# A change to a kernel

A Trainium2 kernel in raw Bass. Each change is traced through the code before it is run; then its result is given, and at the end why.

## The inputs

The reference program's inputs, by name, type and shape:

~~~text
x: float32 [16, 256, 256]
ctx_2048: float32 [16, 256, 512]
mask_BxS2_if0: int32 [16, 256]
mask_BxS2_fk1: float32 [16, 256]
g_xattn: float32 [2]
g_ffn: float32 [2]
L0_xattn_W_in: float32 [256, 256]
L0_xattn_b_in: float32 [256]
L0_xattn_g_res: float32 [256]
L0_xattn_g_init: float32 [512]
L0_ffn_cn_w1: float32 [256, 256]
L0_ffn_cn_b1: float32 [256]
L0_ffn_cn_w2: float32 [256, 128]
L0_ffn_cn_b2: float32 [128]
L0_ffn_cn_w3: float32 [128, 64]
L0_ffn_cn_b3: float32 [64]
L0_ffn_cn_w4: float32 [64, 1]
L0_ffn_cn_b4: float32 [1]
L0_ffn_gc_w1: float32 [256, 128]
L0_ffn_gc_b1: float32 [128]
L0_ffn_gc_w2: float32 [128, 64]
L0_ffn_gc_b2: float32 [64]
L0_ffn_gc_w3: float32 [64, 1]
L0_ffn_gc_b3: float32 [1]
L0_ffn_adaptive_range: float32 [1]
L1_xattn_W_src: float32 [512, 512]
L1_xattn_b_src: float32 [512]
L1_xattn_W_tgt: float32 [256, 256]
L1_xattn_b_tgt: float32 [256]
L1_xattn_W_out: float32 [256, 512]
L1_xattn_b_out: float32 [256]
L1_ffn_U1: float32 [256, 64]
L1_ffn_V1: float32 [64, 1024]
L1_ffn_b1: float32 [1024]
L1_ffn_U2: float32 [1024, 64]
L1_ffn_V2: float32 [64, 256]
L1_ffn_b2: float32 [256]
~~~

## The kernel

This version passes the check below. Parts that the changes do not touch are left out, as marked.

~~~python
import math
from contextlib import ExitStack
import numpy as np
# ... lines 4 to 9 stand in the diff
ACT = mybir.ActivationFunctionType
P = 128
B, S, D, DC = 16, 256, 256, 512
TILES = B * S // P
TS = S // P
DK = D // P
FK = DC // P
GROUP = 512
GT = GROUP // P
NG = B * S // GROUP
HEADS, HD = 8, 32
QH = 4
F = 1024
RANK = 64
CYCLES = 3
ITEMS = 4 * CYCLES
LN_EPS = 1e-5
RMS_EPS = 1e-5
# ... lines 28 to 33 stand in the diff
        return
    eng.wait_ge(sem, count)
def need_alone(eng, sem, count, passed):
    if isinstance(count, int):
        return need(eng, sem, count)
    eng.wait_ge(sem, count)
    eng.sem_inc(passed, 1)
def over_pairs(eng, n, body):
    body(0, 0)
    body(1, 1)
    with eng.Fori(1, n // 2 - 1) as i:
        body(2 * i, 0)
        body(2 * i + 1, 1)
    body(n - 2, 0)
    body(n - 1, 1)
def beyond(b, n):
    return isinstance(b, int) and b >= n
def is_last(b, n):
    return isinstance(b, int) and b == n - 1
def is_first(b):
    return isinstance(b, int) and b == 0
def build(nc, x, ctx_in, lens, mask, g_xattn, g_ffn, w_in, b_in, g_res, g_init,
# ... lines 56 to 59 left out
    ctx_dram = ctx_in.rearrange("b (k p) d -> b p k d", p=P)
    out_dram = out.rearrange("(n c) (k p) d -> n p c k d", c=GROUP // S, p=P)
    with ExitStack() as whole:
        def sb(name, shape, dt=F32, stack=whole):
            return stack.enter_context(nc.sbuf_tensor(name, shape, dt))
        def sem(name):
            return whole.enter_context(nc.semaphore(name))
        bank = [whole.enter_context(nc.psum_tensor(f"bank{i}", [P, 512], F32)) for i in range(8)]
        x_sb = sb("x_sb", [P, TILES, D])
        mu = sb("mu", [P, TILES])
# ... lines 70 to 77 stand in the diff
        sgn = sb("sgn", [P, 1])
        gates = sb("gates", [P, 4])
# ... lines 80 to 90 stand in the diff
        cw1 = sb("cw1", [P, DK, D])
# ... lines 92 to 109 left out
        k_one = sb("k_one", [P, 1])
# ... lines 111 to 119 stand in the diff
        v1_sb = sb("v1_sb", [P, F // P // 2, P])
# ... lines 121 to 124 left out
        n_mv = [sb(f"n_mv{s}", [P, TS, 2]) for s in range(2)]
# ... lines 126 to 131 stand in the diff
            boundT = sb("boundT", [P, TS, B], F32, st)
# ... lines 133 to 136 left out
            a_ctx = [sb(f"a_ctx{s}", [P, TS, DC], F32, st) for s in range(2)]
            a_junk = [[sb(f"a_junk{s}{k}", [P, DC], F32, st) for k in range(TS)] for s in range(2)]
# ... lines 139 to 145 left out
            a_u = [sb(f"a_u{s}", [P, TS, D], F32, st) for s in range(2)]
# ... lines 147 to 152 stand in the diff
            b_h2 = [sb(f"b_h2{g}", [P, GROUP], F32, st) for g in range(4)]
# ... lines 154 to 166 left out
        with ExitStack() as st:
            c_ctx = [sb(f"c_ctx{s}", [P, TS, DC], F32, st) for s in range(2)]
# ... lines 169 to 178 stand in the diff
            c_p = [sb(f"c_p{h}", [P, TS, QH, S], F32, st) for h in range(2)]
            c_pT = [sb(f"c_pT{h}", [P, QH, TS * S], F32, st) for h in range(2)]
            c_mx = [sb(f"c_mx{h}", [P, TS, QH], F32, st) for h in range(2)]
            c_nmx = [sb(f"c_nmx{h}", [P, TS, QH], F32, st) for h in range(2)]
            c_sum = [sb(f"c_sum{h}", [P, TS, QH], F32, st) for h in range(2)]
            c_inv = [sb(f"c_inv{h}", [P, TS, QH], F32, st) for h in range(2)]
# ... lines 185 to 190 left out
        s_lens, s_wa, s_wb, s_wc, s_wd = (sem(n) for n in ("lens_in", "weights_a_in", "weights_b_in",
                                                           "weights_c_in", "weights_d_in"))
        s_zero, s_const, s_vconst = sem("ident_zeroed"), sem("pool_consts"), sem("dve_consts")
        s_bchain, s_boundT_ps, s_boundT = sem("bound_chain"), sem("boundT_in_psum"), sem("boundT_copied")
        s_hit, s_cnt, s_end, s_patch = (sem("hits_ready"), sem("hit_counts_in_psum"), sem("ends_ready"),
                                        sem("patches_ready"))
        s_winT_ps, s_winT = sem("w_inT_in_psum"), sem("w_inT_ready")
        s_wT_ps, s_wT = sem("weightT_in_psum"), sem("weightT_copied")
        s_gate, s_scaled = sem("gates_ready"), sem("weights_scaled")
        s_passed = sem("waits_passed")
        s_x_in = sem("x_in")
        a_ctx_in = [sem(f"a_ctx_in{s}") for s in range(2)]
        a_bn, a_stat, a_ssqd, a_pre, a_scale = (sem("a_" + n) for n in (
            "bn_stats", "moments_ready", "square_sums_ready", "scale_chain", "scales_ready"))
        a_xs_ok, a_xsT_ps, a_xsT_ok, a_u_ok = (sem("a_" + n) for n in (
            "xs_ready", "xsT_in_psum", "xsT_copied", "u_ready"))
        a_z_ok, a_e_ok, a_mT_ok, a_out_ps, a_xb, a_x1 = (sem("a_" + n) for n in (
            "lag_ready", "decay_ready", "mix_ready", "out_in_psum", "bias_added", "x_updated"))
        a_nbn, a_nstat, a_npre, a_next = (sem("a_" + n) for n in (
            "next_bn", "next_moments", "next_chain", "next_stats_ready"))
        b_xn_ok, b_xT_ps, b_o_ok = sem("b_xn_ready"), sem("b_xnT_in_psum"), sem("b_state_ready")
        b_ps = [sem(f"b_layer{i}_in_psum") for i in range(1, 5)]
        b_ok = [sem(f"b_layer{i}_ready") for i in range(1, 5)]
        b_gps, b_gok, b_kbok = sem("b_global_in_psum"), sem("b_global_ready"), sem("b_offset_ready")
        b_mid, b_upd = sem("b_update_chain"), sem("b_cycle_done")
        b_back, b_x2 = sem("b_result_in_psum"), sem("b_x_updated")
        b_nbn, b_nstat, b_npre, b_next = (sem("b_" + n) for n in (
            "next_bn", "next_moments", "next_chain", "next_stats_ready"))
        c_ctx_in = [sem(f"c_ctx_in{s}") for s in range(2)]
        c_xn_ok, c_ctxT_ps, c_ctxT_ok, c_xnT_ps, c_xnT_ok = (sem("c_" + n) for n in (
# ... lines 221 to 226 stand in the diff
        c_pT_ps, c_pT_act, c_pT_dve, c_up_ps, c_up_ok, c_out_ps, c_xb, c_x3 = (sem("c_" + n) for n in (
            "probsT_in_psum", "even_probsT_copied", "odd_probsT_copied", "update_in_psum",
            "update_copied", "out_in_psum", "bias_added", "x_updated"))
        c_nbn, c_nstat, c_npre, c_next = (sem("c_" + n) for n in (
            "next_bn", "next_moments", "next_chain", "next_stats_ready"))
        d_xn_ok, d_xT_ps, d_xT_ok, d_p_ps, d_p_ok, d_h_ps, d_h_ok = (sem("d_" + n) for n in (
            "xn_ready", "xnT_in_psum", "xnT_copied", "lowrank_in_psum", "lowrank_copied",
            "hidden_in_psum", "hidden_ready"))
        d_q_ps, d_q_ok, d_y_ps, d_y_ok, d_xb, d_stored = (sem("d_" + n) for n in (
# ... lines 236 to 241 left out
        loads_a = [
            (win_raw[:], w_in.rearrange("(c p) e -> p c e", p=P)),
            (gres_col[:], column(g_res)), (ginit_b[:], row_on_all(g_init[0:D])),
# ... lines 245 to 248 left out
        loads_c = [
# ... lines 250 to 256 left out
        loads_b = [
# ... lines 258 to 267 left out
        loads_d = [
# ... lines 269 to 274 left out
        weight_turns = ([(wsrc_raw, o, f, wsrcT) for f in range(FK) for o in range(FK)]
                        + [(wtgt_raw, o, f, wtgtT) for f in range(DK) for o in range(DK)]
                        + [(wout_raw, o, f, woutT) for f in range(2 * DK) for o in range(DK)])
        WT_BANKS = len(weight_turns) // 4
        def scores_free(eng, b, hg):
            n = QH // 2 * (2 * b + hg)
            need(eng, c_pT_act, n)
            need(eng, c_pT_dve, n)
        block = whole.enter_context(nc.Block())
# ... lines 284 to 295 stand in the diff
                sp.dma_start(a_ctx[s][:], ctx_dram[b]).then_inc(a_ctx_in[s], 16)
            over_pairs(sp, B, stream_a)
            need(sp, b_nstat, NG)
# ... lines 299 to 305 stand in the diff
                             .rearrange("p (c k) d -> p c k d", k=TS)).then_inc(d_stored, 16)
            over_pairs(sp, NG, store)
            sp.wait_ge(d_stored, 16 * NG)
        @block.gpsimd
        def _(pool):
            nc.gpsimd.memset(ident[:], 0.0).then_inc(s_zero, 1)
            pool.wait_ge(s_zero, 1)
            nc.gpsimd.affine_select(out=ident[:], in_=ident[:], compare_op=ALU.not_equal, fill=1.0,
                                    base=0, pattern=[[-1, P]], channel_multiplier=1).then_inc(s_const, 1)
            nc.gpsimd.iota(iota_row[:], pattern=[[1, S]], base=0, channel_multiplier=0,
# ... lines 316 to 350 left out
            def body_a(b, s):
                if not beyond(b + 2, B):
                    scales_a(b + 2, s)
                if not is_first(b):
                    next_stats(b - 1, 1 - s, TS, n_mv[1 - s], n_tmp[1 - s], a_nstat, a_npre, a_next, b)
                if not is_last(b, B):
                    bias_a(b + 1)
            over_pairs(pool, B, body_a)
# ... lines 359 to 363 left out
            def bias_c(b):
                need(pool, c_xn_ok, b + 1)
# ... lines 366 to 377 stand in the diff
                need(pool, d_xn_ok, n + 1)
                xb = x_sb[:, bass.ds(GT * n, GT), :]
                nc.gpsimd.tensor_tensor(xb, xb, b2_b[:].unsqueeze(1).to_broadcast([P, GT, D]),
                                        ALU.add).then_inc(d_xb, 1)
# ... lines 382 to 400 stand in the diff
            for c in range(DK):
                op = nc.scalar.activation(winT[:, c, :], bank[6][:, c * D:(c + 1) * D], ACT.Copy,
                                          scale=gres_col[:, c:c + 1])
            op.then_inc(s_winT, 1)
            def decays_a(b, s):
                need(act, a_ctx_in[s], 8 * (b - s) + 16)
                need(act, a_scale, b - 1)
                for k in range(TS):
                    op = nc.scalar.activation(a_junk[s][k][:], a_ctx[s][:, k, :], ACT.Square,
# ... lines 410 to 414 left out
            def turned_a(b, s):
                need(act, a_xsT_ps, b + 1)
                need(act, a_out_ps, b - 1)
                nc.scalar.copy(a_xsT[s][:].rearrange("p c t -> p (c t)"), bank[s][:]).then_inc(a_xsT_ok, 1)
            def body_a(b, s):
                if not beyond(b + 2, B):
                    decays_a(b + 2, s)
                if not is_last(b, B):
                    turned_a(b + 1, 1 - s)
            decays_a(0, 0)
# ... lines 425 to 436 stand in the diff
                if not 0 <= m < ITEMS:
# ... lines 438 to 451 left out
            def global_b(step, half):
                act.wait_ge(b_gps, 3 * half + step + 1)
                if step == 0:
# ... lines 455 to 461 left out
            with act.Fori(0, 2) as half:
# ... lines 463 to 470 left out
                for m in range(ITEMS + 3):
# ... lines 472 to 475 left out
                    layer_b(2, half, m - 1)
# ... lines 477 to 488 stand in the diff
                nc.scalar.copy(c_xnT[s][:].rearrange("p c t -> p (c t)"), bank[5][:]).then_inc(c_xnT_ok, 1)
            def exps_c(b, hg, tc):
                n = 2 * b + hg
                need(act, c_s_ok, TS * n + tc + 1)
                need(act, c_pT_ps, QH * (n - 1))
                for j in range(QH):
# ... lines 495 to 498 left out
            def probsT_c(b, hg):
                n = 2 * b + hg
                for j in range(0, QH, 2):
                    need(act, c_pT_ps, QH * n + j + 1)
                    need(act, c_up_ps, n - 1)
                    nc.scalar.copy(c_pT[hg][:, j, :], bank[j][:]).then_inc(c_pT_act, 1)
            def update_c(b, s, hg):
                need(act, c_up_ps, 2 * b + hg + 1)
                need(act, c_out_ps, b - 1)
                nc.scalar.copy(c_upT[s][:, hg, :], bank[6][:, hg * S:(hg + 1) * S]).then_inc(c_up_ok, 1)
            def body_c(b, s):
                last, first = is_last(b, B), is_first(b)
                exps_c(b, 0, 0)
                exps_c(b, 0, 1)
# ... lines 513 to 529 stand in the diff
            act.wait_ge(c_nstat, B)
            act.wait_ge(s_wd, 16 * len(loads_d))
            def xnT_d(n, s):
                need(act, d_xT_ps, n + 1)
                need(act, d_p_ps, n - 1)
                for c in range(DK):
                    op = nc.scalar.copy(d_xnT[s][:, c, :], bank[4 + c][:])
# ... lines 537 to 553 left out
            over_pairs(act, NG, body_d)
        @block.tensor
        def _(pe):
            mm = nc.tensor.matmul
            pe.wait_ge(s_const, 5)
            pe.wait_ge(s_bchain, 4)
            for k in range(TS):
                op = nc.tensor.transpose(bank[0][:, k * B:(k + 1) * B], bound[:, k * P:(k + 1) * P],
                                         ident[0:B, 0:B])
            op.then_inc(s_boundT_ps, 1)
            def count(b, s):
                need(pe, s_hit, b + 1)
                need(pe, s_end, b - 1)
                for k in range(TS):
# ... lines 568 to 573 stand in the diff
                    op = nc.tensor.transpose(bank[6][:, c * D + o * P:c * D + (o + 1) * P],
                                             win_raw[:, o, c * P:(c + 1) * P], ident[:])
# ... lines 576 to 578 left out
            def turn_a(b, s):
                need(pe, a_xs_ok, b + 1)
                need(pe, a_xsT_ok, b - 1)
                for c in range(DK):
                    for k in range(TS):
                        op = nc.tensor.transpose(bank[s][:, c * S + k * P:c * S + (k + 1) * P],
                                                 a_xs[s][:, k, c * P:(c + 1) * P], ident[:])
                op.then_inc(a_xsT_ps, 1)
            def mix_a(b, s):
# ... lines 588 to 591 left out
                for k in range(TS):
                    dst = bank[2 + s][:, k * D:(k + 1) * D]
                    for c in range(DK):
                        mm(dst, a_xsT[s][:, c, k * P:(k + 1) * P], winT[:, c, :], start=c == 0, stop=False)
                    for q in range(TS):
                        op = mm(dst, a_mT[s][:, q, k * P:(k + 1) * P], a_u[s][:, q, :],
                                start=False, stop=q == TS - 1)
                op.then_inc(a_out_ps, 1)
            def body_a(b, s):
                if not is_last(b, B):
                    turn_a(b + 1, 1 - s)
# ... lines 603 to 616 stand in the diff
            pe.wait_ge(a_x1, B)
            def layer_b(layer, half, m):
# ... lines 619 to 622 left out
                if layer == 1:
# ... lines 624 to 627 left out
                    for h in range(DK):
                        for c in range(DK):
                            op = mm((lo, hi)[h][:], cw1[:, c, h * P:(h + 1) * P], b_o[g][:, c, :],
# ... lines 631 to 665 left out
            with pe.Fori(0, 2) as half:
                for g in range(4):
                    pe.wait_ge(b_xn_ok, 4 * half + g + 1)
                    pe.wait_ge(b_x2, 4 * half + g + 1)
                    for c in range(DK):
                        for k in range(GT):
                            op = nc.tensor.transpose(bank[2 * g + c][:, k * P:(k + 1) * P],
                                                     b_xn[g][:, k, c * P:(c + 1) * P], ident[:])
                    op.then_inc(b_xT_ps, 1)
                for m in range(ITEMS + 3):
# ... lines 676 to 683 left out
                    if m >= ITEMS:
# ... lines 685 to 700 stand in the diff
                    for f in range(FK):
# ... lines 702 to 710 stand in the diff
                                                 c_xn[s][:, k, c * P:(c + 1) * P], ident[:])
                op.then_inc(c_xnT_ps, 1)
            def v_c(b, s):
                need(pe, c_k_ok, b + 1)
                for k in range(TS):
                    for f in range(FK):
                        op = mm(bank[4][:, k * D:(k + 1) * D], c_ctxT[s][:, f, k * P:(k + 1) * P],
                                wsrcT[:, f, D:2 * D], start=f == 0, stop=f == FK - 1)
                op.then_inc(c_v_ps, 1)
            def q_c(b, s):
                need(pe, c_xnT_ok, b + 1)
                for m in range(DK):
                    for c in range(DK):
                        op = mm(bank[5][:, m * S:(m + 1) * S], wtgtT[:, c, m * P:(m + 1) * P],
# ... lines 725 to 739 stand in the diff
                n = 2 * b + hg + 2
                need(pe, c_s_ok, TS * (min(n, 2 * B) if isinstance(n, int) else n))
                for j in range(QH):
                    for q in range(TS):
                        for tc in range(TS):
                            op = nc.tensor.transpose(
                                bank[j][:, q * S + tc * P:q * S + (tc + 1) * P],
                                c_p[hg][:, tc, j, q * P:(q + 1) * P], ident[:])
                    op.then_inc(c_pT_ps, 1)
            def update_c(b, s, hg):
                scores_free(pe, b, hg + 1)
                need(pe, c_v_ok, b + 1)
                need(pe, c_up_ok, 2 * b + hg)
                for q in range(TS):
                    for j in range(QH):
                        h = QH * hg + j
                        op = mm(bank[6][j * HD:(j + 1) * HD, hg * S:(hg + 1) * S],
                                c_v[s][:, q, h * HD:(h + 1) * HD], c_pT[hg][:, j, q * S:(q + 1) * S],
                                start=q == 0, stop=q == TS - 1)
                op.then_inc(c_up_ps, 1)
            def out_c(b, s):
                need(pe, c_up_ok, 2 * b + 2)
                need(pe, c_x3, b)
                for k in range(TS):
                    for f in range(2 * DK):
                        src = c_xnT[s][:, f, :] if f < DK else c_upT[s][:, f - DK, :]
                        op = mm(bank[7][:, k * D:(k + 1) * D], src[:, k * P:(k + 1) * P], woutT[:, f, :],
                                start=f == 0, stop=f == 2 * DK - 1)
# ... lines 768 to 799 stand in the diff
            out_c(B - 1, 1)
            pe.wait_ge(s_wd, 16 * len(loads_d))
            pe.wait_ge(c_x3, B)
            def xnT_d(n, s):
                need(pe, d_xn_ok, n + 1)
                need(pe, d_p_ok, n)
                for c in range(DK):
                    for k in range(GT):
                        op = nc.tensor.transpose(bank[4 + c][:, k * P:(k + 1) * P],
                                                 d_xn[s][:, k, c * P:(c + 1) * P], ident[:])
                op.then_inc(d_xT_ps, 1)
            def lowrank_d(n, s):
                need(pe, d_xT_ok, n + 1)
                for c in range(DK):
                    op = mm(bank[4][:], u1_sb[:, c, :], d_xnT[s][:, c, :], start=c == 0, stop=c == DK - 1)
                op.then_inc(d_p_ps, 1)
            def hidden_d(n, s, j):
                need(pe, d_p_ok, n + 1)
                need(pe, d_h_ok, 4 * n + j - 1)
                for e in range(2):
                    rows = slice(e * RANK, (e + 1) * RANK)
# ... lines 821 to 838 left out
            def body_d(n, s):
                first, last = is_first(n), is_last(n, NG)
# ... lines 841 to 862 left out
        def _(dve):
            v = nc.vector
            v.memset(ones_row[:], 1.0).then_inc(s_bchain, 1)
# ... lines 866 to 872 left out
            v.tensor_tensor_scan(bound[:], ones_row[:], lens_f[:], -1.0, ALU.mult, ALU.add).then_inc(s_bchain, 1)
# ... lines 874 to 899 left out
            dve.wait_ge(s_wa, 16 * len(loads_a))
            dve.wait_ge(s_gate, 1)
            v.tensor_scalar(ginit_b[:], ginit_b[:], math.exp(LOGP), None, ALU.mult).then_inc(s_scaled, 1)
            v.tensor_scalar(bin_b[:], bin_b[:], gates[:, 0:1], None, ALU.mult).then_inc(s_scaled, 1)
# ... lines 904 to 955 left out
            def body_a(b, s):
                if not beyond(b + 2, B):
                    moments_a(b + 2, s)
                if not is_first(b):
                    finish_a(b - 1, 1 - s)
                if not is_last(b, B):
# ... lines 962 to 966 left out
            over_pairs(dve, B, body_a)
            finish_a(B - 1, 1)
            dve.wait_ge(s_wb, 16 * len(loads_b))
# ... lines 970 to 973 left out
            v.tensor_scalar(k_tt[:], arange[:], sgn[:], 0.3, ALU.mult, ALU.mult).then_inc(s_vconst, 1)
# ... lines 975 to 980 stand in the diff
                g, n = m % 4, ITEMS * half + m
# ... lines 982 to 991 left out
                v.tensor_tensor(b_o[g][:, 1, :], b_o[g][:, 1, :], b_t1[m % 2][:], ALU.subtract).then_inc(b_upd, 1)
            def rows(t, count):
# ... lines 994 to 1001 left out
            with dve.Fori(0, 2) as half:
# ... lines 1003 to 1017 left out
                for g in range(4):
                    n = 4 * half + g
                    need_alone(dve, b_x2, 4 + n + 1, s_passed)
                    for k in range(GT):
                        op = v.bn_stats(b_st[g][:, k, :], rows(GT * n + k, 1))
                    op.then_inc(b_nbn, 1)
                for g in range(4):
                    n = 4 * half + g
                    need_alone(dve, b_nbn, n + 1, s_passed)
                    need_alone(dve, b_next, 2 * (n + 1), s_passed)
# ... lines 1028 to 1031 left out
            dve.wait_ge(s_wc, 16 * len(loads_c))
            def xn_c(b, s):
                need(dve, c_xnT_ps, b - 1)
                for k in range(TS):
                    op = v.tensor_scalar(c_xn[s][:, k, :], x_sb[:, bass.ds(TS * b + k, 1), :].rearrange("p o d -> p (o d)"),
                                         mu[:, bass.ds(TS * b + k, 1)], rstd[:, bass.ds(TS * b + k, 1)],
                                         ALU.subtract, ALU.mult)
                op.then_inc(c_xn_ok, 1)
# ... lines 1040 to 1047 stand in the diff
                                                ALU.add, ALU.mult)
# ... lines 1049 to 1060 stand in the diff
                n = 2 * b + hg
                need(dve, c_neg_ok, b + 1)
                need(dve, c_p_ok, TS * (n - 1))
                need_alone(dve, c_s_ps, n + 1, s_passed)
                for tc in range(TS):
                    for j in range(QH):
# ... lines 1067 to 1073 left out
            def normalise_c(b, hg):
# ... lines 1075 to 1078 left out
                for tc in range(TS):
                    for j in range(QH):
# ... lines 1081 to 1083 left out
            def probsT_c(b, hg):
                n = 2 * b + hg
                for j in range(1, QH, 2):
                    need(dve, c_pT_ps, QH * n + j + 1)
                    need(dve, c_up_ps, n - 1)
                    v.tensor_copy(c_pT[hg][:, j, :], bank[j][:]).then_inc(c_pT_dve, 1)
            def finish_c(b, s):
# ... lines 1091 to 1093 left out
                v.scalar_tensor_tensor(xb, bank[7][:], gates[:, 2:3], xb, ALU.mult, ALU.add).then_inc(c_x3, 1)
# ... lines 1095 to 1122 stand in the diff
            dve.wait_ge(c_next, 2 * B)
            def xn_d(n, s):
                need(dve, d_xT_ps, n - 1)
                for k in range(GT):
                    t = bass.ds(GT * n + k, 1)
                    op = v.tensor_scalar(d_xn[s][:, k, :], x_sb[:, t, :].rearrange("p o d -> p (o d)"),
                                         mu[:, t], rstd[:, t], ALU.subtract, ALU.mult)
# ... lines 1130 to 1143 left out
            def body_d(n, s):
                first, last = is_first(n), is_last(n, NG)
# ... lines 1146 to 1180 left out
~~~

## The check

Each version is built for the chip and then run in the instruction-level simulator with its race detector on. The run must end, and the outputs must be finite and agree with the reference within bounds. A version can fail by a data race, a semaphore race, a deadlock, NaN or inf, wrong values, a read of memory that it has not written, or a refusal by the build. The simulator fills memory that was never written with NaN and refuses most reads of bytes that still belong to an earlier tile.

## Change 1, to the kernel above

~~~diff
--- before.py
+++ after.py
@@ -4,6 +4,7 @@
 import concourse.bass as bass
 from concourse import mybir
 F32 = mybir.dt.float32
+F32R = mybir.dt.float32r
 I32 = mybir.dt.int32
 BF16 = mybir.dt.bfloat16
 ALU = mybir.AluOpType
@@ -28,6 +29,9 @@
 LOGP = -0.001
 DT = -math.log(-math.expm1(LOGP))
 SCALE = 1.0 / math.sqrt(HD)
+PARTS = 4
+Q_LO, Q_HI, K_HI, K_LO = range(PARTS)
+STACK_DMAS = 3 * QH
 MASKED = -1e30
 def need(eng, sem, count):
     if isinstance(count, int) and count <= 0:
@@ -70,8 +74,6 @@
         rstd = sb("rstd", [P, TILES])
         ident = sb("ident", [P, P])
         ones_bf = sb("ones_bf", [P, P], BF16)
-        ones_row = sb("ones_row", [B, S])
-        iota_row = sb("iota_row", [P, S])
         q1_col = sb("q1_col", [P, TS])
         lag_floor = sb("lag_floor", [P, TS])
         neg_half = sb("neg_half", [P, 2 * TS])
@@ -80,11 +82,7 @@
         gates_raw = sb("gates_raw", [P, 4])
         mask_b = sb("mask_b", [P, B, S])
         mask_col = sb("mask_col", [P, B, TS])
-        patches_b = sb("patches_b", [P, B, S])
-        winT = sb("winT", [P, DK, D])
         gres_col = sb("gres_col", [P, DK])
-        ginit_b = sb("ginit_b", [P, D])
-        bin_b = sb("bin_b", [P, D])
         bout_b = sb("bout_b", [P, D])
         b2_b = sb("b2_b", [P, D])
         bv_b = sb("bv_b", [P, D])
@@ -111,9 +109,6 @@
         wsrcT = sb("wsrcT", [P, FK, 2 * D])
         wtgtT = sb("wtgtT", [P, DK, D])
         woutT = sb("woutT", [P, 2 * DK, D])
-        wsrc_raw = sb("wsrc_raw", [P, FK, DC])
-        wtgt_raw = sb("wtgt_raw", [P, DK, D])
-        wout_raw = sb("wout_raw", [P, DK, 2 * D])
         bk_col = sb("bk_col", [P, DK])
         bq_col = sb("bq_col", [P, DK])
         u1_sb = sb("u1_sb", [P, DK, 2 * RANK])
@@ -126,6 +121,11 @@
         n_tmp = [sb(f"n_tmp{s}", [P, TS]) for s in range(2)]
         with ExitStack() as st:
             lens_i = sb("lens_i", [B, S], I32, st)
+            ones_row = sb("ones_row", [B, S], F32, st)
+            iota_row = sb("iota_row", [P, S], F32, st)
+            winT = sb("winT", [P, DK, D], F32, st)
+            ginit_b = sb("ginit_b", [P, D], F32, st)
+            bin_b = sb("bin_b", [P, D], F32, st)
             lens_f = sb("lens_f", [B, S], F32, st)
             bound = sb("bound", [B, S], F32, st)
             wrap = sb("wrap", [B, S], F32, st)
@@ -147,6 +147,10 @@
             a_z = [sb(f"a_z{s}", [P, TS, S], F32, st) for s in range(2)]
             a_e = [sb(f"a_e{s}", [P, TS, S], F32, st) for s in range(2)]
             a_mT = [sb(f"a_mT{s}", [P, TS, S], F32, st) for s in range(2)]
+            patches_b = sb("patches_b", [P, B, S], F32, st)
+            wsrc_raw = sb("wsrc_raw", [P, FK, DC], F32, st)
+            wtgt_raw = sb("wtgt_raw", [P, DK, D], F32, st)
+            wout_raw = sb("wout_raw", [P, DK, 2 * D], F32, st)
         with ExitStack() as st:
             b_o = [sb(f"b_o{g}", [P, DK, GROUP], F32, st) for g in range(4)]
             b_h1 = [sb(f"b_h1{g}", [P, DK, GROUP], F32, st) for g in range(4)]
@@ -169,10 +173,11 @@
             c_ctxT = [sb(f"c_ctxT{s}", [P, FK, S], F32, st) for s in range(2)]
             c_xn = [sb(f"c_xn{s}", [P, TS, D], F32, st) for s in range(2)]
             c_xnT = [sb(f"c_xnT{s}", [P, DK, S], F32, st) for s in range(2)]
-            c_kT = [sb(f"c_kT{s}", [P, DK, S], F32, st) for s in range(2)]
-            c_qT = [sb(f"c_qT{s}", [P, DK, S], F32, st) for s in range(2)]
+            c_kT = sb("c_kT", [P, DK, S], F32, st)
+            c_qT = sb("c_qT", [P, DK, S], F32, st)
+            c_parts = sb("c_parts", [P, PARTS, DK, S], F32R, st)
+            c_stack = [sb(f"c_stack{s}", [3 * HD, 2, QH, DK, S], F32R, st) for s in range(2)]
             c_v = [sb(f"c_v{s}", [P, TS, D], F32, st) for s in range(2)]
-            c_vb = sb("c_vb", [P, TS, D], F32, st)
             c_upT = [sb(f"c_upT{s}", [P, DK, S], F32, st) for s in range(2)]
             c_neg = [sb(f"c_neg{s}", [P, S], F32, st) for s in range(2)]
             c_s = [sb(f"c_s{h}", [P, TS, QH, S], F32, st) for h in range(2)]
@@ -221,6 +226,8 @@
             "xn_ready", "ctxT_in_psum", "ctxT_copied", "xnT_in_psum", "xnT_copied"))
         c_k_ps, c_k_ok, c_q_ps, c_q_ok, c_v_ps, c_vraw, c_v_ok = (sem("c_" + n) for n in (
             "kT_in_psum", "kT_ready", "qT_in_psum", "qT_ready", "v_in_psum", "v_biased", "v_ready"))
+        c_k_split, c_qhi_ok, c_qlo_ok, c_stack_in = (sem("c_" + n) for n in (
+            "k_parts_ready", "q_high_ready", "q_low_ready", "stacks_in"))
         c_neg_ok, c_s_ps, c_mx_ok, c_s_ok, c_p_ok, c_inv_ok, c_pn_ok = (sem("c_" + n) for n in (
             "mask_bias_ready", "scores_in_psum", "max_ready", "scores_ready", "probs_ready",
             "inverse_sums_ready", "probs_normalised"))
@@ -284,12 +291,21 @@
         @block.sync
         def _(sp):
             sp.dma_start(lens_i[:], lens).then_inc(s_lens, 16)
+            for dst, src in loads_a:
+                sp.dma_start(dst, src, allow_slow_non_contiguous=True).then_inc(s_wa, 16)
             sp.dma_start(a_ctx[0][:], ctx_dram[0]).then_inc(a_ctx_in[0], 16)
+            sp.dma_start(a_ctx[1][:], ctx_dram[1]).then_inc(a_ctx_in[1], 16)
+            for dst, src in loads_c:
+                sp.dma_start(dst, src, allow_slow_non_contiguous=True).then_inc(s_wc, 16)
             for q in range(4):
                 sp.dma_start(x_sb[:, q * TILES // 4:(q + 1) * TILES // 4, :].rearrange("p (b k) d -> p b k d", k=TS),
                              x_dram[q * B // 4:(q + 1) * B // 4].rearrange("b p k d -> p b k d")).then_inc(s_x_in, 16)
+            for dst, src in loads_b:
+                sp.dma_start(dst, src, allow_slow_non_contiguous=True).then_inc(s_wb, 16)
+            for dst, src in loads_d:
+                sp.dma_start(dst, src, allow_slow_non_contiguous=True).then_inc(s_wd, 16)
             def stream_a(b, s):
-                if is_first(b):
+                if isinstance(b, int) and b < 2:
                     return
                 need(sp, a_u_ok, b - 1)
                 need(sp, a_ssqd, b - 1)
@@ -299,7 +315,23 @@
             def stream_c(b, s):
                 need(sp, c_ctxT_ps, 2 * (b - 1))
                 sp.dma_start(c_ctx[s][:], ctx_dram[b]).then_inc(c_ctx_in[s], 16)
-            over_pairs(sp, B, stream_c)
+            def stack_c(b, s):
+                need_alone(sp, c_k_split, 2 * b + 2, s_passed)
+                need_alone(sp, c_qlo_ok, b + 1, s_passed)
+                need_alone(sp, c_s_ps, 2 * (b - 1), s_passed)
+                for c, (first, step) in enumerate(((Q_HI, K_HI - Q_HI), (Q_LO, K_HI - Q_LO), (Q_HI, K_LO - Q_HI))):
+                    for j in range(QH):
+                        sp.dma_start(
+                            c_stack[s][c * HD:(c + 1) * HD, :, j, :, :].rearrange("p a g t -> p a (g t)").bitcast(F32),
+                            c_parts[j * HD:(j + 1) * HD, first:first + step + 1:step, :, :]
+                            .rearrange("p a g t -> p a (g t)").bitcast(F32)).then_inc(c_stack_in, 16)
+            def body_stack(b, s):
+                stack_c(b, s)
+                if not beyond(b + 2, B):
+                    stream_c(b + 2, s)
+            stream_c(0, 0)
+            stream_c(1, 1)
+            over_pairs(sp, B, body_stack)
             def store(n, s):
                 need(sp, d_y_ok, 2 * (n + 1))
                 sp.dma_start(out_dram[n], x_sb[:, bass.ds(GT * n, GT), :]
@@ -366,12 +398,28 @@
                 xb = x_sb[:, bass.ds(TS * b, TS), :]
                 nc.gpsimd.tensor_tensor(xb, xb, bout_b[:].unsqueeze(1).to_broadcast([P, TS, D]),
                                         ALU.add).then_inc(c_xb, 1)
+            def split_k(b):
+                need_alone(pool, c_k_ok, b + 1, s_passed)
+                need_alone(pool, c_stack_in, 16 * STACK_DMAS * b, s_passed)
+                nc.gpsimd.tensor_copy(c_parts[:, K_HI, :, :], c_kT[:]).then_inc(c_k_split, 1)
+                need(pool, c_k_split, 2 * b + 1)
+                nc.gpsimd.tensor_tensor(c_parts[:, K_LO, :, :], c_kT[:], c_parts[:, K_HI, :, :].bitcast(F32),
+                                        ALU.subtract).then_inc(c_k_split, 1)
+            def split_q(b):
+                need(pool, c_qhi_ok, b + 1)
+                nc.gpsimd.tensor_tensor(c_parts[:, Q_LO, :, :], c_qT[:], c_parts[:, Q_HI, :, :].bitcast(F32),
+                                        ALU.subtract).then_inc(c_qlo_ok, 1)
             def body_c(b, s):
                 if not is_last(b, B):
+                    split_k(b + 1)
                     bias_c(b + 1)
                 if not is_first(b):
                     next_stats(b - 1, 1 - s, TS, n_mv[1 - s], n_tmp[1 - s], c_nstat, c_npre, c_next, b)
+                if not is_last(b, B):
+                    split_q(b + 1)
+            split_k(0)
             bias_c(0)
+            split_q(0)
             over_pairs(pool, B, body_c)
             next_stats(B - 1, 1, TS, n_mv[1], n_tmp[1], c_nstat, c_npre, c_next, B)
             def bias_d(n, s):
@@ -382,19 +430,17 @@
             over_pairs(pool, NG, bias_d)
         @block.scalar
         def _(act):
-            for dst, src in loads_a:
-                act.dma_start(dst, src, allow_slow_non_contiguous=True).then_inc(s_wa, 16)
-            for dst, src in loads_c:
-                act.dma_start(dst, src, allow_slow_non_contiguous=True).then_inc(s_wc, 16)
-            for dst, src in loads_b:
-                act.dma_start(dst, src, allow_slow_non_contiguous=True).then_inc(s_wb, 16)
-            for dst, src in loads_d:
-                act.dma_start(dst, src, allow_slow_non_contiguous=True).then_inc(s_wd, 16)
             def ends(b, s):
                 need(act, s_cnt, b + 1)
                 need(act, s_patch, b - 1)
                 nc.scalar.activation(bmask[s][:], bank[2 + s][:, 0:S], ACT.Sign).then_inc(s_end, 1)
             over_pairs(act, B, ends)
+            for t in range(WT_BANKS):
+                raw, _, f, turned = weight_turns[4 * t]
+                act.wait_ge(s_wT_ps, t + 1)
+                rows = 512 // turned.shape[2]
+                nc.scalar.copy(turned[:, f:f + rows, :],
+                               bank[4 + t % 2][:].rearrange("p (f o) -> p f o", f=rows)).then_inc(s_wT, 1)
             act.wait_ge(s_wa, 16 * len(loads_a))
             nc.scalar.activation(gates[:], gates_raw[:], ACT.Tanh).then_inc(s_gate, 1)
             act.wait_ge(s_winT_ps, 1)
@@ -425,12 +471,6 @@
             decays_a(1, 1)
             turned_a(0, 0)
             over_pairs(act, B, body_a)
-            for t in range(WT_BANKS):
-                raw, _, f, turned = weight_turns[4 * t]
-                act.wait_ge(s_wT_ps, t + 1)
-                rows = 512 // turned.shape[2]
-                nc.scalar.copy(turned[:, f:f + rows, :],
-                               bank[4 + t % 2][:].rearrange("p (f o) -> p f o", f=rows)).then_inc(s_wT, 1)
             act.wait_ge(a_out_ps, B)
             act.wait_ge(s_wb, 16 * len(loads_b))
             def layer_b(layer, half, m):
@@ -477,12 +517,15 @@
                     layer_b(1, half, m)
             act.wait_ge(b_nstat, NG)
             act.wait_ge(s_wc, 16 * len(loads_c))
-            def ctxT_c(b, s):
-                for h in range(2):
-                    need(act, c_ctxT_ps, 2 * b + h + 1)
-                    need(act, c_v_ps, b - 1)
-                    nc.scalar.copy(c_ctxT[s][:, 2 * h:2 * h + 2, :].rearrange("p c t -> p (c t)"),
-                                   bank[4 + h][:]).then_inc(c_ctxT_ok, 1)
+            def ctxT_c(b, s, h):
+                need(act, c_ctxT_ps, 2 * b + h + 1)
+                need(act, c_v_ps, b - 1)
+                nc.scalar.copy(c_ctxT[s][:, 2 * h:2 * h + 2, :].rearrange("p c t -> p (c t)"),
+                               bank[4 + h][:]).then_inc(c_ctxT_ok, 1)
+            def high_q(b):
+                need(act, c_q_ok, b + 1)
+                need(act, c_stack_in, 16 * STACK_DMAS * b)
+                nc.scalar.copy(c_parts[:, Q_HI, :, :], c_qT[:]).then_inc(c_qhi_ok, 1)
             def xnT_c(b, s):
                 need(act, c_xnT_ps, b + 1)
                 need(act, c_out_ps, b - 1)
@@ -513,17 +556,24 @@
                 if not first:
                     probsT_c(b - 1, 1)
                     update_c(b - 1, 1 - s, 1)
-                if not beyond(b + 2, B):
-                    ctxT_c(b + 2, s)
                 exps_c(b, 1, 0)
                 if not last:
                     xnT_c(b + 1, 1 - s)
                 exps_c(b, 1, 1)
+                if not beyond(b + 2, B):
+                    ctxT_c(b + 2, s, 0)
+                if not last:
+                    high_q(b + 1)
                 probsT_c(b, 0)
+                if not beyond(b + 2, B):
+                    ctxT_c(b + 2, s, 1)
                 update_c(b, s, 0)
-            ctxT_c(0, 0)
+            ctxT_c(0, 0, 0)
+            ctxT_c(0, 0, 1)
             xnT_c(0, 0)
-            ctxT_c(1, 1)
+            high_q(0)
+            ctxT_c(1, 1, 0)
+            ctxT_c(1, 1, 1)
             over_pairs(act, B, body_c)
             probsT_c(B - 1, 1)
             update_c(B - 1, 1, 1)
@@ -568,6 +618,14 @@
                     op = mm(bank[2 + s][:, 0:S], ones_bf[:], hit[s][k][:], start=k == 0, stop=k == TS - 1)
                 op.then_inc(s_cnt, 1)
             over_pairs(pe, B, count)
+            pe.wait_ge(s_wc, 16 * len(loads_c))
+            for t in range(WT_BANKS):
+                need(pe, s_wT, t - 1)
+                for q in range(4):
+                    raw, o, f, _ = weight_turns[4 * t + q]
+                    op = nc.tensor.transpose(bank[4 + t % 2][:, q * P:(q + 1) * P],
+                                             raw[:, o, f * P:(f + 1) * P], ident[:])
+                op.then_inc(s_wT_ps, 1)
             pe.wait_ge(s_wa, 16 * len(loads_a))
             for c in range(DK):
                 for o in range(DK):
@@ -603,14 +661,6 @@
                 mix_a(b, s)
             turn_a(0, 0)
             over_pairs(pe, B, body_a)
-            pe.wait_ge(s_wc, 16 * len(loads_c))
-            for t in range(WT_BANKS):
-                need(pe, s_wT, t - 1)
-                for q in range(4):
-                    raw, o, f, _ = weight_turns[4 * t + q]
-                    op = nc.tensor.transpose(bank[4 + t % 2][:, q * P:(q + 1) * P],
-                                             raw[:, o, f * P:(f + 1) * P], ident[:])
-                op.then_inc(s_wT_ps, 1)
             pe.wait_ge(s_wb, 16 * len(loads_b))
             pe.wait_ge(s_vconst, 8)
             pe.wait_ge(s_wT, WT_BANKS)
@@ -685,16 +735,15 @@
                         back_b(half, m - ITEMS)
                 back_b(half, 3)
             pe.wait_ge(b_x2, NG + 4)
-            def ctxT_c(b, s):
+            def ctxT_c(b, s, h):
                 need(pe, c_ctx_in[s], 8 * (b - s) + 16)
-                for h in range(2):
-                    need(pe, (c_v_ok, c_q_ok)[h], b - h if not isinstance(b, int) or b > 1 else b)
-                    for c in range(2):
-                        for k in range(TS):
-                            f = 2 * h + c
-                            op = nc.tensor.transpose(bank[4 + h][:, c * S + k * P:c * S + (k + 1) * P],
-                                                     c_ctx[s][:, k, f * P:(f + 1) * P], ident[:])
-                    op.then_inc(c_ctxT_ps, 1)
+                need(pe, (c_v_ok, c_q_ok)[h], b)
+                for c in range(2):
+                    for k in range(TS):
+                        f = 2 * h + c
+                        op = nc.tensor.transpose(bank[4 + h][:, c * S + k * P:c * S + (k + 1) * P],
+                                                 c_ctx[s][:, k, f * P:(f + 1) * P], ident[:])
+                op.then_inc(c_ctxT_ps, 1)
             def k_c(b, s):
                 need(pe, c_ctxT_ok, 2 * b + 2)
                 for m in range(DK):
@@ -702,9 +751,9 @@
                         op = mm(bank[4][:, m * S:(m + 1) * S], wsrcT[:, f, m * P:(m + 1) * P],
                                 c_ctxT[s][:, f, :], start=f == 0, stop=f == FK - 1)
                 op.then_inc(c_k_ps, 1)
-            def xnT_c(b, s, ctx_turned):
+            def xnT_c(b, s):
                 need(pe, c_xn_ok, b + 1)
-                need(pe, c_ctxT_ok, 2 * ctx_turned)
+                need(pe, c_ctxT_ok, 2 * b + 2)
                 for c in range(DK):
                     for k in range(TS):
                         op = nc.tensor.transpose(bank[5][:, c * S + k * P:c * S + (k + 1) * P],
@@ -725,15 +774,13 @@
                                 c_xnT[s][:, c, :], start=c == 0, stop=c == DK - 1)
                 op.then_inc(c_q_ps, 1)
             def scores_c(b, s, hg):
-                need(pe, c_q_ok, b + 1)
-                need(pe, c_k_ok, b + 1)
+                need(pe, c_stack_in, 16 * STACK_DMAS * (b + 1))
                 scores_free(pe, b, hg - 1)
                 need(pe, c_s_ok, TS * (2 * b + hg))
                 for tc in range(TS):
                     for j in range(QH):
-                        rows = slice(j * HD, (j + 1) * HD)
-                        op = mm(bank[j][:, tc * S:(tc + 1) * S], c_qT[s][rows, hg, tc * P:(tc + 1) * P],
-                                c_kT[s][rows, hg, :], start=True, stop=True)
+                        op = mm(bank[j][:, tc * S:(tc + 1) * S], c_stack[s][:, 0, j, hg, tc * P:(tc + 1) * P],
+                                c_stack[s][:, 1, j, hg, :], start=True, stop=True)
                 op.then_inc(c_s_ps, 1)
             def probsT_c(b, hg):
                 need(pe, c_pn_ok, 2 * b + hg + 1)
@@ -768,32 +815,36 @@
                 op.then_inc(c_out_ps, 1)
             def body_c(b, s):
                 last, first = is_last(b, B), is_first(b)
+                if not last:
+                    k_c(b + 1, 1 - s)
                 scores_c(b, s, 0)
                 if not last:
-                    k_c(b + 1, 1 - s)
+                    v_c(b + 1, 1 - s)
                 if not first:
                     probsT_c(b - 1, 1)
                 if not last:
-                    v_c(b + 1, 1 - s)
+                    xnT_c(b + 1, 1 - s)
                 if not first:
                     update_c(b - 1, 1 - s, 1)
                 scores_c(b, s, 1)
-                if not beyond(b + 2, B):
-                    ctxT_c(b + 2, s)
                 if not first:
                     out_c(b - 1, 1 - s)
-                if not last:
-                    xnT_c(b + 1, 1 - s, B if beyond(b + 3, B) else b + 3)
-                probsT_c(b, 0)
+                if not beyond(b + 2, B):
+                    ctxT_c(b + 2, s, 0)
                 if not last:
                     q_c(b + 1, 1 - s)
+                probsT_c(b, 0)
+                if not beyond(b + 2, B):
+                    ctxT_c(b + 2, s, 1)
                 update_c(b, s, 0)
-            ctxT_c(0, 0)
+            ctxT_c(0, 0, 0)
+            ctxT_c(0, 0, 1)
             k_c(0, 0)
-            xnT_c(0, 0, 1)
+            xnT_c(0, 0)
             v_c(0, 0)
             q_c(0, 0)
-            ctxT_c(1, 1)
+            ctxT_c(1, 1, 0)
+            ctxT_c(1, 1, 1)
             over_pairs(pe, B, body_c)
             probsT_c(B - 1, 1)
             update_c(B - 1, 1, 1)
@@ -975,6 +1026,7 @@
             v.tensor_scalar(k_gt[:], arange[:], sgn[:], 0.7, ALU.mult, ALU.mult)
             v.tensor_scalar(k_one[:], sgn[:], 0.1, None, ALU.mult).then_inc(s_vconst, 1)
             dve.wait_ge(s_vconst, 8)
+            dve.wait_ge(s_wT, WT_BANKS)
             dve.wait_ge(a_next, 2 * B)
             dve.sem_inc(b_x2, 4)
             def cycle_b(half, m):
@@ -1040,8 +1092,9 @@
             def neg_c(b, s):
                 v.tensor_scalar(c_neg[s][:], mask_b[:, bass.ds(b, 1), :].rearrange("p o t -> p (o t)"), 0.0, MASKED,
                                 ALU.is_equal, ALU.mult).then_inc(c_neg_ok, 1)
-            def biased(dst, src_bank, col, b, ps, ok):
+            def biased(dst, src_bank, col, b, ps, ok, used, use_count):
                 need(dve, ps, b + 1)
+                need(dve, used, use_count)
                 for m in range(DK):
                     op = v.scalar_tensor_tensor(dst[:, m, :], src_bank[:, m * S:(m + 1) * S], col[:, m:m + 1],
                                                 mask_b[:, bass.ds(b, 1), :].rearrange("p o t -> p (o t)"),
@@ -1049,12 +1102,12 @@
                 op.then_inc(ok, 1)
             def v_c(b, s):
                 need(dve, c_v_ps, b + 1)
-                v.tensor_tensor(c_vb[:], bank[4][:].rearrange("p (k d) -> p k d", k=TS),
+                need(dve, c_up_ps, 2 * (b - 1))
+                v.tensor_tensor(c_v[s][:], bank[4][:].rearrange("p (k d) -> p k d", k=TS),
                                 bv_b[:].unsqueeze(1).to_broadcast([P, TS, D]), ALU.add).then_inc(c_vraw, 1)
                 need(dve, c_vraw, b + 1)
-                need(dve, c_up_ps, 2 * (b - 1))
-                for k in range(TS):
-                    op = v.tensor_scalar(c_v[s][:, k, :], c_vb[:, k, :],
+                for k in range(TS):
+                    op = v.tensor_scalar(c_v[s][:, k, :], c_v[s][:, k, :],
                                          mask_col[:, bass.ds(b, 1), k], None, ALU.mult)
                 op.then_inc(c_v_ok, 1)
             def maxima_c(b, s, hg):
@@ -1095,28 +1148,28 @@
                 next_moments(b, s, c_nbn, c_nstat, c_next, c_x3)
             def body_c(b, s):
                 last, first = is_last(b, B), is_first(b)
+                if not last:
+                    biased(c_kT, bank[4], bk_col, b + 1, c_k_ps, c_k_ok, c_k_split, 2 * (b + 1))
                 maxima_c(b, s, 0)
                 if not last:
-                    biased(c_kT[1 - s], bank[4], bk_col, b + 1, c_k_ps, c_k_ok)
                     xn_c(b + 1, 1 - s)
                     neg_c(b + 1, 1 - s)
+                    v_c(b + 1, 1 - s)
                 if not first:
                     probsT_c(b - 1, 1)
                 normalise_c(b, 0)
-                if not last:
-                    v_c(b + 1, 1 - s)
                 maxima_c(b, s, 1)
                 if not first:
                     finish_c(b - 1, 1 - s)
+                if not last:
+                    biased(c_qT, bank[5], bq_col, b + 1, c_q_ps, c_q_ok, c_qlo_ok, b + 1)
                 probsT_c(b, 0)
-                if not last:
-                    biased(c_qT[1 - s], bank[5], bq_col, b + 1, c_q_ps, c_q_ok)
                 normalise_c(b, 1)
             xn_c(0, 0)
             neg_c(0, 0)
-            biased(c_kT[0], bank[4], bk_col, 0, c_k_ps, c_k_ok)
+            biased(c_kT, bank[4], bk_col, 0, c_k_ps, c_k_ok, c_k_split, 0)
             v_c(0, 0)
-            biased(c_qT[0], bank[5], bq_col, 0, c_q_ps, c_q_ok)
+            biased(c_qT, bank[5], bq_col, 0, c_q_ps, c_q_ok, c_qlo_ok, 0)
             over_pairs(dve, B, body_c)
             probsT_c(B - 1, 1)
             finish_c(B - 1, 1)
~~~

### Trace

1. The hunks in order.
   - Constants: `F32R`, `PARTS`, `Q_LO, Q_HI, K_HI, K_LO` = 0, 1, 2, 3, and `STACK_DMAS` = 12.
   - SBUF: `ones_row`, `iota_row`, `winT`, `ginit_b`, `bin_b`, `patches_b` and the three `*_raw` tensors move into the first stack. `c_kT` and `c_qT` become single, `c_vb` goes, `c_parts` and `c_stack` arrive.
   - Semaphores: `c_k_split`, `c_qhi_ok`, `c_qlo_ok`, `c_stack_in`.
   - SP: takes the weight loads from ACT, loads `a_ctx[1]` early, and runs `stack_c` with `stream_c(b + 2)`.
   - Pool: `split_k`, `split_q`.
   - ACT and PE: weight turning moves before phase A; `ctxT_c` is split by half; `high_q` is added; scores read `c_stack`; the PE body is reordered.
   - DVE: a wait on `s_wT`, `biased` takes a use count, `v_c` works in place in `c_v[s]`, and the body is reordered.

2. Space. Phase C gains 8 KiB (`c_parts`) and 32 KiB (`c_stack`: 2*4*2*256*4 = 16 KiB, twice), and loses 2 + 2 + 2 KiB. The persistent part loses 1+1+2+1+1+16+8+2+4 = 36 KiB. Net for phase C is -2 KiB; phase A is unchanged. No growth.

3. Does phase B overwrite the moved raw tensors while they are read? PE turns them before phase A, and ACT copies the banks. DVE has `dve.wait_ge(s_wT, WT_BANKS)` before its first phase B signal, `dve.sem_inc(b_x2, 4)`. PE also waits on `s_wT`, and ACT performed the copies itself. `winT` is read by `mix_a`, whose results precede `a_next` at 2 * B. The first writes of phase B are therefore behind those reads.

4. Early turning uses banks 4 and 5. `count` uses 2 and 3, the w_in transpose uses 6, and `turn_a` and `mix_a` use 0 to 3. The order of waits is `count` with `ends`, then turning with the ACT copies, on both engines alike. No cycle appears in the printed lines.

5. Are the stack slices right? `(Q_HI, 1)` gives 1:3:1 = parts 1, 2; `(Q_LO, 2)` gives 0:3:2 = parts 0, 2; `(Q_HI, 2)` gives 1:4:2 = parts 1, 3. The 96-row contraction is qh·kh + ql·kh + qh·kl, as intended. Each DMA takes its partitions from dim 0 alone, 32 of them, which is the form the Trainium skill's DMA page requires.

6. Does sharing `c_stack_in` let later DMAs fill an earlier count? The Trainium skill's DMA page warns of two DMAs in flight on one semaphore. `stack_c(b + 1)` needs `c_k_split` at 2b + 4, and `split_k(b + 1)` first waits `16 * STACK_DMAS * (b + 1)`. So all twelve of trip b have landed before any of trip b + 1 starts, and PE waits only for full totals.

7. Reuse of the parts and of the stacks. `K_HI`/`K_LO` are written after `c_stack_in` at 192b; `Q_HI` has the same wait on ACT; `Q_LO` follows `split_k` on Pool. `c_stack[s]` is rewritten after `c_s_ps` reaches 2(b - 1), which covers both score groups of b - 2. `c_kT` waits `c_k_split`, and `c_qT` waits `c_qlo_ok`, which follows `high_q`. Covered.

8. Banks 4 and 5 in phase C. `ctxT_c(b + 2, s, 0)` needs `c_v_ok` b + 2, which is v of b + 1, the previous user of bank 4. Half 1 needs `c_q_ok` b + 2, the previous user of bank 5. `k_c` and `xnT_c` both wait on `c_ctxT_ok` 2b + 2. Ordered.

9. Now the DVE reorder. The new body is k bias, `maxima_c(b, s, 0)`, `xn_c`, `neg_c`, `v_c(b + 1, 1 - s)`, and only then `if not first: probsT_c(b - 1, 1)`. Inside `v_c`, `need(dve, c_up_ps, 2 * (b - 1))` now stands before the first op. Can the PE update that meets this wait run without the later DVE `probsT_c`?

10. Trip b = 0. `v_c(1, 1)` needs `c_up_ps` 0, so `need` returns at once. `probsT_c(0, 0)` later increments `c_pT_dve` for j = 1 and 3, to 2. PE's `update_c(0, 0, 0)` calls `scores_free(pe, 0, 1)`, whose n = 2 * (0 + 1) = 2. That is met, and `c_up_ps` becomes 1.

11. Trip b = 1, still static (`body(1, 1)`). DVE reaches `v_c(2, 0)`, which waits `c_up_ps` >= 2 * (2 - 1) = 2. The value is 1. The second increment is PE's `update_c(0, 0, 1)`, in PE body 1 after `scores_c(1, 1, 0)`, `v_c(2, 0)`, `probsT_c(0, 1)` and `xnT_c(2, 0)`.

12. That update opens with `scores_free(pe, 0, 2)`: n = 2 * (0 + 2) = 4, so `need(pe, c_pT_dve, 4)`. `c_pT_dve` stands at 2. Its two further increments come from `v.tensor_copy(c_pT[hg][:, j, :], ...)` in DVE's `probsT_c(0, 1)`, which DVE issues after `v_c(2, 0)` in the same body.

13. So DVE waits for PE's update of (0, 1), and PE waits for DVE's copies for (0, 1). Could another increment break this? In the printed code `c_up_ps` is raised only in PE `update_c`, and `c_pT_dve` only in DVE `probsT_c`. Both engines run their own streams in order, so neither can pass its wait. The old order had `probsT_c(b - 1, 1)` and `normalise_c(b, 0)` ahead of `v_c`, which avoided the circle.

14. The remaining places. The in-place `v_c` has `need(dve, c_vraw, b + 1)` between its two ops, closing that read after write. SP's `stack_c(0)` and `stack_c(1)` do not depend on the stuck pair, so the run does get as far as trip 1. float32r outputs on Pool and ACT go to SBUF, and the Trainium skill does not say that these engines may not write that type; a refusal there stays a small possibility.

15. Weighing. The hang in trip 1 of phase C lies on every schedule, because it depends only on program order within DVE and PE. Nothing in the earlier phases showed a race. A build refusal over the float32r operands is the only rival that would be met sooner, and nothing printed supports it. The forecast is a deadlock: DVE on `c_up_ps` >= 2 and PE on `c_pT_dve` >= 4.

Verdict before the run: it deadlocks (chance of passing: 3 in 100).

### Result

The version deadlocked.

~~~text
DeadlockException: Deadlock detected!
simulate(): machine quiescent with 22 timeline(s) still parked — deadlock:
  core 0 I-1135: parked on SemWait { wait: SyncWait { sync_type: semaphore, id: 194, ant_name: Some("c_update_in_psum"), wait_mode: sem_ge_imm, wait_value: Some(2), wait_reg: None }, receive_overhead_ns: 8 }
  core 0 I-182: parked on SemWait { wait: SyncWait { sync_type: semaphore, id: 182, ant_name: Some("c_q_low_ready"), wait_mode: sem_ge_reg, wait_value: None, wait_reg: Some("SP_tmp_179") }, receive_overhead_ns: 0 }
  core 0 I-2330: parked on SemWait { wait: SyncWait { sync_type: semaphore, id: 193, ant_name: Some("c_odd_probsT_copied"), wait_mode: sem_ge_imm, wait_value: Some(4), wait_reg: None }, receive_overhead_ns: 12 }
  core 0 I-4454: parked on SemWait { wait: SyncWait { sync_type: semaphore, id: 194, ant_name: Some("c_update_in_psum"), wait_mode: sem_ge_imm, wait_value: Some(2), wait_reg: None }, receive_overhead_ns: 7 }
[cut]
~~~

## Trying a fix

Steps 11 to 13 found it. `c_update_in_psum` >= 2 parks DVE's `v_c(2, 0)` and also fits ACT's `update_c(0, 0, 1)`; `c_odd_probsT_copied` >= 4 is PE's `scores_free(pe, 0, 2)`. SP's `c_q_low_ready` wait follows from them. The list is cut.

~~~diff
--- before.py
+++ after.py
@@ -1155,8 +1155,9 @@
                     xn_c(b + 1, 1 - s)
                     neg_c(b + 1, 1 - s)
-                    v_c(b + 1, 1 - s)
                 if not first:
                     probsT_c(b - 1, 1)
                 normalise_c(b, 0)
+                if not last:
+                    v_c(b + 1, 1 - s)
                 maxima_c(b, s, 1)
                 if not first:
~~~

DVE now copies the odd parts of (b - 1, 1) before it waits for the update that reads them, so `c_up_ps` can reach 2b. `v_c` still precedes `maxima_c(b, s, 1)`, and PE needs `c_v_ok` only later, in `ctxT_c(b + 2, s, 0)`. No count or size changes. The printed waits of the five engines close without another circle. What remains is a race or a wrong float32r value in later trips that the hang hid; a pass is the likelier end. Chance of passing: 80 in 100.

The patched version passed the check.

The pass confirms that the hang is gone, and no race or wrong value hidden behind it was reported; the patched version was not run on a chip. It cures the circle. It gives up one part of the change, the DVE place of `v_c` ahead of `probsT_c(b - 1, 1)`. Being behind `normalise_c(b, 0)` too is more than the circle asks.

## Why change 1 failed

The rule comes from the code: an engine runs its stream in order, so a wait must not precede that engine's own increment on which it depends. Before the change, the place of DVE's `probsT_c(b - 1, 1)` ahead of `v_c` kept to it. On a chip the same semaphore waits are unsatisfiable, which the Trainium skill's page on debugging hangs lists as a cause of hangs; not run.

The trace in hindsight. The forecast was right. Steps 9 to 13 decide it and hold; the message prints the awaited values 2 and 4, not the values reached. The build doubt over float32r outputs in step 14 is settled for this build, since the program reached the simulator. The claim there that `stack_c(0)` and `stack_c(1)` are free of the stuck pair fits SP parked on a later, register-held count. Step 4 rests on printed lines only and says so. The trace named no second fault, and the patched version showed none.

To carry over. When a reorder moves a semaphore wait earlier, or an increment later, on one engine, work out the wait's count for the first trips and check that the other engines can reach it without an increment that now stands later on the waiting engine.
